# A change to a kernel

A Trainium2 kernel in raw Bass. Each change is traced through the code before it is run; then its result is given, and at the end why.

## The inputs

From the reference program:

~~~python
kernel_name = 'mk_conv_preact_d4_conv_nchw128_4a3cc7'
~~~

The reference program's inputs, by name, type and shape:

~~~text
x: float32 [8, 128, 64, 64]
L0_conv_conv_w: float32 [64, 64, 3, 3]
L0_conv_conv_b: float32 [64]
L0_conv_expand_w: float32 [64, 128]
L0_conv_concat_w: float32 [128, 64]
L0_conv_concat_b: float32 [64]
L0_conv_ln_g: float32 [64]
L0_conv_ln_b: float32 [64]
L0_conv_in_w: float32 [64, 256]
L0_conv_in_b: float32 [256]
L0_conv_conv1d_w: float32 [3, 128]
L0_conv_conv1d_b: float32 [128]
L0_conv_xproj_w: float32 [128, 36]
L0_conv_dt_w: float32 [4, 128]
L0_conv_dt_b: float32 [128]
L0_conv_A_log: float32 [128, 16]
L0_conv_D_ssm: float32 [128]
L0_conv_out_w: float32 [128, 64]
L0_conv_out_b: float32 [64]
L1_conv_w_down: float32 [128, 128, 9]
L1_conv_w_up: float32 [128, 128, 9]
L1_conv_w_right: float32 [128, 128, 9]
L1_conv_w_left: float32 [128, 128, 9]
L2_conv_w1: float32 [128, 128, 5, 1]
L2_conv_w3: float32 [128, 1, 3, 1]
L2_conv_w4: float32 [128, 3, 1, 8]
L3_conv_offset_w: float32 [27, 128, 3, 3]
L3_conv_offset_b: float32 [27]
L3_conv_dcn_w: float32 [128, 128, 3, 3]
L3_conv_dcn_b: float32 [128]
L3_conv_gamma: float32 [128]
L3_conv_beta: float32 [128]
~~~

## The kernel

This version passes the check below. Parts that the changes do not touch are left out, as marked.

~~~python
from contextlib import ExitStack
import concourse.bass as bass
import numpy as np
from concourse import mybir
F32 = mybir.dt.float32
F32R = mybir.dt.float32r
U32 = mybir.dt.uint32
ALU = mybir.AluOpType
ACT = mybir.ActivationFunctionType
AX_X = mybir.AxisListType.X
P = 128
B, H, W = 8, 64, 64
HW = H * W
CH = 512
NCH = HW // CH
# ... lines 16 to 23 left out
CREDIT = 32
def after(eng, sem, k, lag=0):
    eng.wait_ge(sem, k + (1 + CREDIT - lag))
def apart(eng, passed):
    eng.sem_inc(passed, 1)
def host_constants():
    ident = np.eye(P, dtype=np.float32)
    group_mean = np.kron(np.eye(P // 4), np.full((4, 4), 0.25)).astype(np.float32)
# ... lines 32 to 39 left out
    small = np.concatenate([ident, group_mean, mean64, centre, pick], axis=1)
# ... lines 41 to 47 left out
def group_norm_scales(nc, ctx_outer, G, summed=False):
    with ExitStack() as ctx:
# ... lines 50 to 56 left out
        S = done * (B + 8)
        G.gn_done += 1
        with nc.Block() as block:
            @block.vector
            def _(dve):
# ... lines 62 to 90 left out
            def _(pe):
                pe.wait_ge(s_step, S + B + 3)
                nc.tensor.matmul(ps[:].rearrange("p a b -> p (a b)"), G.group_mean, moments[:].rearrange("p a b -> p (a b)"),
                                 start=True, stop=True).then_inc(s_ps, 1)
            @block.scalar
            def _(act):
                act.wait_ge(s_step, S + B + 6)
                nc.scalar.activation(mv[:, :, 0], mean[:, 1, :], ACT.Sqrt, bias=G.eps5[:, 0:1]).then_inc(s_std, 1)
def layer1(nc, G, outer, x1_dram):
# ... lines 100 to 103 left out
    with ExitStack() as ctx:
# ... lines 105 to 136 left out
        with nc.Block() as block:
            @block.sync
            def _(sp):
# ... lines 140 to 150 left out
            def _(pool):
# ... lines 152 to 164 left out
            def _(act):
# ... lines 166 to 212 left out
            def _(pe):
# ... lines 214 to 229 left out
            def _(dve):
# ... lines 231 to 262 left out
class Layer2Weights:
# ... lines 264 to 266 left out
        self.G = G
        G.w7, G.edge, G.w4 = sb(outer, "l2_w7", [P, K7, P]), sb(outer, "l2_edge", [P, 4, P]), sb(outer, "l2_w4", [P, GT, P])
# ... lines 269 to 277 left out
    def make(self, pool):
# ... lines 279 to 295 left out
        for e, (a, b1) in enumerate([(0, 3), (0, 4), (2, 0), (2, 1)]):
# ... lines 297 to 301 left out
def load_images_and_weights(nc, G, T, x_dram, clear):
    with ExitStack() as ctx:
# ... lines 304 to 321 left out
        with nc.Block() as block:
            @block.gpsimd
            def _(pool):
# ... lines 325 to 334 left out
            def _(sp):
# ... lines 336 to 358 left out
            def _(pe):
# ... lines 360 to 370 left out
            def _(act):
# ... lines 372 to 374 left out
            def _(dve):
# ... lines 376 to 414 left out
        with nc.Block() as block:
            @block.sync
            def _(sp):
# ... lines 418 to 421 left out
def layer0(nc, G, x_dram, x1_dram, c_dram):
# ... lines 423 to 427 left out
    with ExitStack() as ctx:
# ... lines 429 to 485 left out
        s.B, s.dA, s.U, s.S, s.HC, s.sum = (sem(n) for n in ("B", "dA", "U", "S", "HC", "sum"))
# ... lines 487 to 538 left out
        def front_act(g, b, c, what):
# ... lines 540 to 605 left out
            if what == "round B, C":
# ... lines 607 to 609 left out
                act.wait_ge(s.c_stored, 16 * g + (16 + CREDIT - 32))
# ... lines 611 to 650 left out
        def program(eng, at, chunk, front, finish, before=lambda: None):
# ... lines 652 to 673 left out
        with nc.Block() as block:
            @block.sync
            def _(sp):
# ... lines 677 to 702 left out
                def spread_C(g, c):
# ... lines 704 to 706 left out
                    sp.wait_ge(s.c_stored, 16 * g + (16 + CREDIT))
# ... lines 708 to 738 left out
                for q in credited:
                    sp.sem_inc(q, CREDIT)
# ... lines 741 to 762 left out
            def _(pe):
# ... lines 764 to 788 left out
                def chunk(g, b, c, prev, parts_ahead):
                    tap = taps(g, c)
                    for n in range(NS):
# ... lines 792 to 801 left out
                        for _ in range(CONV_AT.get(n, 0)):
# ... lines 803 to 811 left out
            def _(act):
# ... lines 813 to 853 left out
            def _(pool):
# ... lines 855 to 870 left out
                        parts_ahead(n)
                program(pool, POOL_AT, chunk, front_pool, result)
            @block.vector
            def _(dve):
                def gated(g, c):
                    after(dve, s.sum, NS * g + NS - 1)
                    after(dve, s.sz, g)
                    dve.tensor_tensor(sz[:, c % 4, :], pY[:], sz[:, c % 4, :], ALU.mult).then_inc(s.y, 1)
                def chunk(g, b, c, prev, parts_ahead):
                    def product(n):
                        m = NS * g + n
                        after(dve, s.B, m)
                        if n == 0:
                            after(dve, s.dtx, g)
                        dve.tensor_tensor(pB[:, n % NB, :], dtx[:, c % 2, :], pB[:, n % NB, :], ALU.mult).then_inc(s.U, 1)
                    product(0)
                    for n in range(NS):
                        m = NS * g + n
                        if n + 1 < NS:
                            product(n + 1)
                        after(dve, s.U, m)
                        after(dve, s.dA, m)
                        if n % 4 == 0:
                            after(dve, s.HC, m + 3, NS)
                        dve.tensor_tensor_scan(h[:, n, :], dA[:, n % NDA, :], pB[:, n % NB, :],
                                               T.zero[:, 0:1] if c == 0 else h[:, n, CH - 1:CH],
                                               ALU.mult, ALU.add).then_inc(s.S, 1)
                        if prev and n == 2:
                            gated(*prev[0::2])
                        parts_ahead(n)
                def finish(g, b, c):
                    gated(g, c)
                program(dve, DVE_AT, chunk, front_dve, finish)
def layers2_and_3(nc, G, x1_dram, x3_dram, out):
    E = W + 1
    NT = CH // P
    NG = TAPS * NT
    DEEP = 3
    BEHIND = 2
    RING, ring = DEEP * NT, G.ring
    assert RING == G.RING
    GN = 11
    NM = 13
    NO = 3 * TAPS
    QUAD, QUADS = 32, P // 32
    NCLEAR = -(-E * 2 * P // ((RING - HW // (4 * P)) * 4 * P))
    SPAN = 2 * P
    ROUNDS = E * E // SPAN + 1
    TILES = 4
    IMAGE_STORES = [len(range(i, ROUNDS, TILES)) for i in range(TILES)]
    IMAGE_STORES[(ROUNDS - 1) % TILES] += 1
    assert E * E == (ROUNDS - 1) * SPAN + P + 1 and ROUNDS % 2 == 1
    LU = GT + K7
    L_PE, L_ROWS, L_GATE, L_UPDATE = {}, {}, {}, {}
    for i in range(NCH):
        for j in range(LU):
            L_PE.setdefault(1 + (LU * i + j) // 3, []).append((i, j))
        L_ROWS[LU * i // 3] = i
# ... lines 929 to 935 stand in the diff
    FIRST_CHUNK_AT = T_AT + 6 + len(STEPS)
    T_PE, T_ROWS, T_OFFS, T_TURN, T_MASK, T_INDEX = {}, {}, {}, {}, {}, {}
    for i in range(NCH):
        at = T_AT + NT * i
        for j in range(TAPS):
            T_PE.setdefault(at + (0, 2, 3)[j // QUADS], []).append((i, j))
        T_ROWS[at - 1] = i
        T_OFFS[at + 4] = i
        T_TURN[at + 5] = i
        T_MASK[at + 6] = i
# ... lines 946 to 956 stand in the diff
        def sem(name):
            return ctx.enter_context(nc.semaphore(name))
        table = G.table
        base = sb("d_base", [P, 2, NCH, NG])
        off_w = sb("d_off_w", [P, TAPS + 1, QUAD])
        off_b = sb("d_off_b", [P, 1])
        dcn_w = sb("d_dcn_w", [P, TAPS, P])
        vecs = sb("d_vecs", [P, 3])
        w7, edge, w4 = G.w7, G.edge, G.w4
        s_const, s_zero, s_border = sem("d_constants"), sem("d_zeros"), sem("d_border_zeroed")
        with ExitStack() as ctx2:
            def sb2(name, shape, dt=F32):
                return ctx2.enter_context(nc.sbuf_tensor(name, shape, dt))
            def bank(name, shape):
                return ctx2.enter_context(nc.psum_tensor(name, shape, F32))
            xn2 = sb2("l2_xn", [P, 2, ROWS + 2 * PADH, WP])
            gate = sb2("l2_gate", [P, CH])
            zero = sb2("d_zero", [P, PADH * WP])
            st3 = sb2("d_stats", [P, NCH * 6])
            mv3 = sb2("d_mv", [P, 2])
            mom, gm = sb2("d_moments", [P, 2]), sb2("d_group_moments", [P, 2])
            t3 = sb2("d_gn_tmp", [P, 2])
            norms = sb2("d_norms", [P, 2, 2])
            x1 = gate
            xn = sb2("d_xn", [P, 2, (ROWS + 3) * E + 2])
            om_s = sb2("d_om", [P, CH])
            tT = sb2("d_tT", [P, 2, 4 * P])
            mask = sb2("d_mask", [P, NG])
            V, F, T1 = (sb2(f"d_{n}", [P, 2, NG]) for n in ("V", "F", "T1"))
            I = sb2("d_I", [P, 2, NG], mybir.dt.int32)
            WT = sb2("d_WT", [P, 2, 2, NG])
            J = sb2("d_J", [P, NG])
            tb = sb2("d_table_base", [P, 1])
            IDX = sb2("d_idx", [P, NCH, NG], U32)
            W4 = sb2("d_w4", [P, NCH, NG * 4])
            idx_now = sb2("d_idx_now", [P, 2, NG], U32)
            w_now = sb2("d_w_now", [P, 2, NG * 4])
            R = sb2("d_mix", [P, 3, NT, P])
            samp = sb2("d_samp", [P, 3, CH])
# ... lines 996 to 1001 stand in the diff
            ps_out = bank("d_ps_out", [P, CH])
            s_offs = sem("d_offsets_out")
            s_omT = sem("d_offsets_turned")
            s_tabT = sem("d_table_turned")
            s_tT = sem("d_table_tile_out")
            s_tab = [sem(f"d_table_stored{i}") for i in range(TILES)]
            s_math = sem("d_index_steps")
            s_mix, s_acc = sem("d_mixed"), sem("d_mix_steps")
            s_turn = sem("d_samples_turned")
            s_samp = sem("d_samples_out")
            s_dcn = sem("d_taps_summed")
            s_out = sem("d_output_kept")
            s_xn2, s_t4, s_gate = sem("c_xn_ready"), sem("c_gate_summed"), sem("c_gate_copied")
            s_t3, s_prod, s_x, s_st2 = sem("c_conv_done"), sem("c_product"), sem("c_x_updated"), sem("c_stats")
            s_add, s_st1 = sem("c_x1_added"), sem("c_x1_stats")
            s_gn, s_gm, s_sd = sem("d_gn_steps"), sem("d_gn_moments"), sem("d_gn_deviation")
            s_xn, s_conv, s_mask = sem("d_xn_ready"), sem("d_offsets_summed"), sem("d_mask")
            credited = (s_offs, s_omT, s_tabT, s_tT, s_math, s_mix, s_turn, s_samp, s_dcn, s_out, s_xn2, s_t4, s_gate,
                        s_t3, s_prod, s_x, s_st2, s_add, s_st1, s_gn, s_gm, s_sd, s_xn, s_conv, s_mask)
            s_x3 = sem("c_x3_stored")
            s_x1 = sem("c_x1_landed")
            def table_tile(s, m):
                if s.sampling or m % TILES < 2:
                    return tT[:, m % 2, :]
                return samp[:, m % 2, :]
            def table_bank(s, m):
                return ps_b if s.sampling or m % 2 == 0 else ps_s[0]
            s_wnow, s_inow, s_r0, s_st = sem("d_w_now"), sem("d_idx_now"), sem("d_corner0"), sem("d_stats")
            s_passed, s_passed_dve, s_passed_act = (sem(f"d_waits_passed{n}") for n in ("", "_dve", "_act"))
            s_land = [sem(f"d_tap_landed{i}") for i in range(DEEP)]
            s_tb = sem("d_table_base_set")
            XV = G.X[:].rearrange("p b (h w) -> p b h w", h=H)
            XF = G.X[:].rearrange("p b f -> p (b f)")
            SF = G.stats[:].rearrange("p b c s -> p (b c) s")
            SI = G.stats[:].rearrange("p b c s -> p b (c s)")
            class Pass:
                def __init__(self, p, sampling=True, preparing=True, first=False, adding=True):
                    self.p, self.sampling, self.preparing, self.first = p, sampling, preparing, first
                    self.adding = preparing and adding
                    self.q = p + 1
                def ahead(self, at, n):
                    if self.preparing and n in at:
                        return self.q, at[n]
                    if self.sampling and n + ALL in at:
                        return self.p, at[n + ALL]
                    return None
            def passes(eng, image, end=lambda: None):
                image(Pass(-1, sampling=False))
                image(Pass(0, first=True))
                with eng.Fori(1, B - 2) as p:
                    image(Pass(p))
                image(Pass(B - 2, adding=False))
                image(Pass(B - 1, preparing=False))
                end()
            with nc.Block() as block:
                @block.sync
                def _(sp):
# ... lines 1059 to 1063 left out
                    for s in credited:
                        sp.sem_inc(s, CREDIT)
# ... lines 1066 to 1075 left out
                    def image(s):
# ... lines 1077 to 1084 left out
                        if s.adding:
                            load_x1(q + 1, 0)
                        flat = table[q % 2]
                        for m in range(ROUNDS):
                            if s.adding and m in X1_LOAD:
                                load_x1(q + 1, X1_LOAD[m])
# ... lines 1091 to 1105 left out
                def _(pool):
# ... lines 1107 to 1111 left out
                    def image(s):
# ... lines 1113 to 1120 left out
                        for c in range(NCH):
# ... lines 1122 to 1124 left out
                            for k in range(TAPS):
                                after(pool, s_mix, TAPS * gG + k, DEEP)
                                apart(pool, s_passed)
                                for m in range(NT * k, NT * k + NT):
# ... lines 1129 to 1133 left out
                @block.scalar
                def _(act):
                    act.wait_ge(s_zero, 4)
                    def rows(dst, ready, p, c, above, below, side, scale, bias):
                        top, bottom = c == 0, c == NCH - 1
                        for r, k in ((0, above if top else 0), (above + ROWS, below if bottom else 0)):
                            if k:
                                act.activation(dst[:, r:r + k, :], zero[:, 0:k * dst.shape[2]].rearrange("p (h w) -> p h w", h=k),
                                               ACT.Copy)
                        lo = above if top else 0
                        n = above + ROWS + below - lo - (below if bottom else 0)
                        first = ROWS * c + lo - above
                        apart(act, s_passed_act)
                        act.activation(dst[:, lo:lo + n, side:side + W], XV[:, p, first:first + n, :],
                                       ACT.Identity, bias=bias, scale=scale).then_inc(ready, 1)
                    def keep_samples(gG, k):
                        after(act, s_turn, TAPS * gG + k)
                        after(act, s_dcn, TAPS * gG + k, 3)
                        act.activation(samp[:, k % 3, :], ps_s[k % 3][:].rearrange("p t c -> p (t c)"),
                                       ACT.Copy).then_inc(s_samp, 1)
                    def keep_output(gG):
                        act.wait_ge(s_dcn, TAPS * gG + (TAPS + CREDIT))
                        apart(act, s_passed_act)
                        act.activation(XF[:, bass.ds(CH * gG, CH)], ps_out[:], ACT.Identity,
                                       bias=vecs[:, 0:1]).then_inc(s_out, 1)
                    def sample(s, c, k):
                        gG = NCH * s.p + c
                        if k == 0:
                            act.wait_ge(s_wnow, gG + 1)
                            if c == 0:
                                act.wait_ge(s_x3, 16 * s.p + 16)
                        act.wait_ge(s_land[k % DEEP], 16 * NT * (TAPS // DEEP) * gG + 16 * NT * (k // DEEP + 1))
                        after(act, s_turn, TAPS * gG + k, 3)
                        for t in range(NT):
                            m = NT * k + t
                            r0 = act.activation(R[:, k % 3, t, :], ring[:, m % RING, 0:P], ACT.Copy,
                                                scale=w_now[:, c % 2, 4 * m:4 * m + 1])
                        r0.then_inc(s_r0, 1)
                        if k >= BEHIND:
                            keep_samples(gG, k - BEHIND)
                        elif not (s.first and c == 0):
                            keep_samples(gG - 1, k - BEHIND + TAPS)
                        if k == BEHIND and not (s.first and c == 0):
                            keep_output(gG - 1)
                    def deviation(q, which):
                        after(act, s_gn, GN * (2 * q + which) + 8)
                        act.activation(t3[:, 1:2], t3[:, 0:1], ACT.Sqrt, bias=G.eps5[:, 0:1]).then_inc(s_sd, 1)
                    def prepare(s, n):
                        if s.preparing:
                            q = s.q
                            if n in L_ROWS:
                                i = L_ROWS[n]
                                after(act, s_t3, NCH * q + i, 2)
                                if i == 0:
                                    after(act, s_gn, GN * 2 * q + (GN - 1))
                                rows(xn2[:, i % 2, :, :], s_xn2, q, i, PADH, PADH, PADW, norms[:, 0, 0:1], norms[:, 0, 1:2])
                            if n in L_GATE:
                                gL = NCH * q + L_GATE[n]
# ... lines 1192 to 1200 stand in the diff
                            gT = NCH * q + i
                            if i == 0:
                                after(act, s_gn, GN * 2 * q + (2 * GN - 1))
                                if not s.sampling:
                                    act.wait_ge(s_const, 16 * 7)
                                    act.wait_ge(s_border, 32)
                            after(act, s_conv, gT, 2)
                            rows(xn[:, i % 2, 0:(ROWS + 3) * E].rearrange("p (h w) -> p h w", w=E), s_xn, q, i, 2, 1, 1,
                                 norms[:, 1, 0:1], norms[:, 1, 1:2])
                        if s.preparing and n in T_TILE:
                            q, m = s.q, T_TILE[n]
                            after(act, s_tabT, ROUNDS * q + m)
                            before = m - (2 if s.sampling else TILES)
                            if before >= 0:
                                act.wait_ge(s_tab[before % TILES], 16 * IMAGE_STORES[before % TILES] * q + 16 * (before // TILES + 1))
                            act.activation(table_tile(s, m), table_bank(s, m)[:].rearrange("p t c -> p (t c)"), ACT.Copy).then_inc(s_tT, 1)
                        if s.ahead(T_OFFS, n):
                            q, i = s.ahead(T_OFFS, n)
                            gT = NCH * q + i
                            after(act, s_conv, gT)
                            after(act, s_omT, gT, 1)
                            act.activation(om_s[:], ps_a[:], ACT.Identity, bias=off_b[:, 0:1]).then_inc(s_offs, 1)
                        if s.ahead(T_MASK, n):
                            q, i = s.ahead(T_MASK, n)
                            gT = NCH * q + i
                            after(act, s_omT, gT)
                            act.wait_ge(s_math, NM * gT + CREDIT)
                            act.activation(mask[:].rearrange("p (k t) -> p k t", t=NT),
                                           ps_om[:, :, 2 * TAPS:].rearrange("p t k -> p k t"),
                                           ACT.Sigmoid).then_inc(s_mask, 1)
                    def image(s):
                        for n in range(ALL):
                            if s.sampling:
                                sample(s, n // TAPS, n % TAPS)
                            prepare(s, n)
                    def end():
                        for k in range(TAPS - BEHIND, TAPS):
                            keep_samples(B * NCH - 1, k)
                        keep_output(B * NCH - 1)
                    deviation(0, 0)
                    passes(act, image, end=end)
                @block.tensor
                def _(pe):
                    def contract(gG, k):
                        pe.wait_ge(s_samp, TAPS * gG + (k + 1 + CREDIT))
                        if k == 0:
                            pe.wait_ge(s_out, gG + CREDIT)
                        pe.matmul(ps_out[:], dcn_w[:, k, :], samp[:, k % 3, :], start=(k == 0),
                                  stop=(k == TAPS - 1)).then_inc(s_dcn, 1)
                    def gate_tap(q, i, k):
                        gL = NCH * q + i
                        if k == 0:
                            after(pe, s_xn2, gL)
                            after(pe, s_gate, gL, 1)
                            if i == 0:
                                after(pe, s_tT, ROUNDS * q, 1)
                        mm = pe.matmul(ps_b[:].rearrange("p t (h w) -> p (t h) w", w=W), w4[:, k, :],
                                       xn2[:, i % 2, PADH:PADH + ROWS, 2 * k:2 * k + W], start=(k == 0), stop=(k == GT - 1))
                        if k == GT - 1:
                            mm.then_inc(s_t4, 1)
                    def column_tap(q, i, j):
                        gL = NCH * q + i
                        o3 = ps_a[:].rearrange("p (h w) -> p h w", w=W)
                        if j == 0:
                            after(pe, s_prod, gL, 1)
                            if i == 0:
                                after(pe, s_offs, NCH * q, 1)
                        if j == K7 - 1:
                            for at, first, row in ((0, 0, 0), (NCH - 1, 2, ROWS - 1)):
                                if i == at:
                                    for e in range(2):
                                        y = PADH + (e if at == 0 else ROWS - 2 + e)
                                        pe.matmul(o3[:, row, :], edge[:, first + e, :], xn2[:, i % 2, y, PADW:PADW + W],
                                                  start=False, stop=False, skip_group_check=True)
                        mm = pe.matmul(o3, w7[:, j, :], xn2[:, i % 2, j:j + ROWS, PADW:PADW + W],
                                       start=(j == 0), stop=(j == K7 - 1), skip_group_check=True)
                        if j == K7 - 1:
                            mm.then_inc(s_t3, 1)
                    def turn_table(s, q, m):
                        i = min(m // 2, NCH - 1)
                        after(pe, s_tT, ROUNDS * q + m, 1 if s.sampling else 2)
                        if m == 2 * i:
                            after(pe, s_xn, NCH * q + i)
                        if m == 0:
                            after(pe, s_gate, NCH * q + (NCH - 1))
                        each = 2 if m < ROUNDS - 1 else 1
                        for later in range(2):
                            for dy in range(2):
                                first = SPAN * m - E * (ROWS * i - 1) + E * dy + later
                                turned = pe.transpose(table_bank(s, m)[:, 2 * later + dy, :],
                                                      xn[:, i % 2, first:first + each * (P - 1) + 1:each], G.ident)
                        turned.then_inc(s_tabT, 1)
                    def offset_tap(q, i, tap):
                        gT = NCH * q + i
                        if tap == 0:
                            after(pe, s_xn, gT)
                            after(pe, s_offs, gT, 1)
                            if i == 0:
                                after(pe, s_prod, NCH * q + (NCH - 1))
                        ki, kj = tap // 3, tap % 3
                        at = E * (1 + ki) + kj
                        quad = tap % QUADS
                        mm = pe.matmul(ps_a[QUAD * quad:QUAD * (quad + 1), :], off_w[:, tap, :],
                                       xn[:, i % 2, at:at + ROWS * E].rearrange("p (h w) -> p h w", w=E)[:, :, 0:W],
                                       start=(tap < QUADS), stop=(tap + QUADS >= TAPS))
                        if tap == TAPS - 1:
                            mm.then_inc(s_conv, 1)
                    def sample(s, c, k):
                        gG = NCH * s.p + c
                        pe.wait_ge(s_samp, TAPS * gG + (k - 3 + 1 + CREDIT))
                        after(pe, s_mix, TAPS * gG + k)
                        for t in range(NT):
                            turned = pe.transpose(ps_s[k % 3][:, t, :], R[:, k % 3, t, :], G.ident)
                        turned.then_inc(s_turn, 1)
                        if k >= BEHIND:
                            contract(gG, k - BEHIND)
                        elif not (s.first and c == 0):
# ... lines 1318 to 1324 stand in the diff
                                if j < GT:
                                    gate_tap(s.q, i, j)
# ... lines 1327 to 1336 stand in the diff
                            if n in T_TABLE:
                                turn_table(s, s.q, T_TABLE[n])
                            for i, tap in T_PE.get(n, ()):
                                offset_tap(s.q, i, tap)
                        if s.ahead(T_TURN, n):
                            q, i = s.ahead(T_TURN, n)
# ... lines 1343 to 1350 stand in the diff
                            turned.then_inc(s_omT, 1)
                    def image(s):
                        for n in range(ALL):
                            if s.sampling:
                                sample(s, n // TAPS, n % TAPS)
                            prepare(s, n)
                    group_moments(0, 0)
                    def end():
                        for k in range(TAPS - BEHIND, TAPS):
                            contract(B * NCH - 1, k)
                    passes(pe, image, end=end)
                @block.vector
                def _(dve):
                    def update(q, i):
                        gL = NCH * q + i
                        after(dve, s_t3, gL)
                        after(dve, s_gate, gL)
                        dve.tensor_tensor(gate[:], ps_a[:], gate[:], ALU.mult).then_inc(s_prod, 1)
                        after(dve, s_prod, gL)
                        if i + 1 < NCH:
                            after(dve, s_xn2, gL + 1)
                        apart(dve, s_passed_dve)
                        x = G.X[:, q, CH * i:CH * (i + 1)]
                        dve.tensor_tensor(x, x, gate[:], ALU.add).then_inc(s_x, 1)
                        after(dve, s_x, gL)
                        apart(dve, s_passed_dve)
                        dve.bn_stats(SF[:, gL, :], x).then_inc(s_st2, 1)
                    def add_x1(q, i):
                        gA = NCH * q + i
                        x = XF[:, bass.ds(CH * gA, CH)]
                        if not (isinstance(q, int) and q == 0):
                            dve.wait_ge(s_x1, 16 * gA + (16 - 16 * NCH))
                            apart(dve, s_passed_dve)
                            dve.tensor_tensor(x, x, x1[:], ALU.add).then_inc(s_add, 1)
                        after(dve, s_add, gA)
                        apart(dve, s_passed_dve)
                        dve.bn_stats(SF[:, gA, :], x).then_inc(s_st1, 1)
                    def image_norm(q, which, first, last):
                        step_0, norm = GN * (2 * q + which), norms[:, which, :]
                        def do(step, make, alone=False):
                            if not first <= step < last:
                                return
                            after(dve, s_gn, step_0 + step, 1)
                            if alone:
                                apart(dve, s_passed_dve)
                            make().then_inc(s_gn, 1)
                        if first == 0:
                            after(dve, (s_st1, s_st2)[which], NCH * q + (NCH - 1))
                        do(0, lambda: dve.tensor_scalar(st3[:], SI[:, q, :], 1.0, None, ALU.mult), True)
                        do(1, lambda: dve.bn_aggr(mv3[:], st3[:]), True)
                        do(2, lambda: dve.tensor_copy(mom[:, 0:1], mv3[:, 0:1]))
                        do(3, lambda: dve.tensor_tensor(t3[:, 0:1], mv3[:, 0:1], mv3[:, 0:1], ALU.mult))
# ... lines 1403 to 1409 stand in the diff
                        if first == 9:
                            after(dve, s_sd, 2 * q + which)
                        do(9, lambda: dve.reciprocal(norm[:, 0:1], t3[:, 1:2]))
                        do(10, lambda: dve.scalar_tensor_tensor(norm[:, 1:2], gm[:, 0:1], -1.0, norm[:, 0:1], ALU.mult, ALU.mult))
                    def next_table(s):
                        dve.wait_ge(s_math, NM * NCH * s.q + CREDIT)
                        dve.tensor_scalar(tb[:], tb[:], -1.0, float(E * E + 1), ALU.mult, ALU.add).then_inc(s_tb, 1)
                        dve.wait_ge(s_tb, s.q)
                        apart(dve, s_passed_dve)
                    def indices(q, i, first, last):
                        gT = NCH * q + i
                        def do(step, make):
                            if not first <= step < last:
                                return
                            dve.wait_ge(s_math, NM * gT + (step + CREDIT))
                            make().then_inc(s_math, 1)
                        if first == 0:
                            after(dve, s_mask, gT)
                        do(0, lambda: dve.tensor_tensor(V[:].rearrange("p a (k t) -> p a k t", t=NT),
                                                        ps_om[:, :, 0:2 * TAPS].rearrange("p t (k a) -> p a k t", a=2),
                                                        base[:, :, i, :].rearrange("p a (k t) -> p a k t", t=NT), ALU.add))
                        do(1, lambda: dve.tensor_scalar(V[:], V[:], 0.0, float(H + 1), ALU.max, ALU.min))
                        do(2, lambda: dve.tensor_copy(I[:], V[:]))
                        do(3, lambda: dve.tensor_copy(F[:], I[:]))
                        do(4, lambda: dve.tensor_tensor(T1[:], F[:], V[:], ALU.is_gt))
                        do(5, lambda: dve.tensor_tensor(F[:], F[:], T1[:], ALU.subtract))
                        do(6, lambda: dve.tensor_scalar(F[:], F[:], float(H), None, ALU.min))
                        do(7, lambda: dve.tensor_tensor(WT[:, :, 1, :], V[:], F[:], ALU.subtract))
                        do(8, lambda: dve.tensor_scalar(WT[:, :, 0, :], WT[:, :, 1, :], -1.0, 1.0, ALU.mult, ALU.add))
                        do(9, lambda: dve.scalar_tensor_tensor(J[:], F[:, 0, :], float(E), F[:, 1, :], ALU.mult, ALU.add))
                        do(10, lambda: dve.tensor_scalar(IDX[:, i, :], J[:], tb[:, 0:1], None, ALU.add))
                        do(11, lambda: dve.tensor_tensor(WT[:, 0, :, :], WT[:, 0, :, :],
                                                         mask[:].unsqueeze(1).to_broadcast([P, 2, NG]), ALU.mult))
                        do(12, lambda: dve.tensor_tensor(
                            W4[:, i, :].rearrange("p (n x y) -> p n x y", x=2, y=2),
                            WT[:, 1, :, :].rearrange("p x n -> p n x").unsqueeze(3).to_broadcast([P, NG, 2, 2]),
                            WT[:, 0, :, :].rearrange("p y n -> p n y").unsqueeze(2).to_broadcast([P, NG, 2, 2]),
                            ALU.mult))
                    def next_chunk(p, c):
                        gG = NCH * p + c
                        dve.wait_ge(s_math, NM * gG + (NM + CREDIT))
                        dve.tensor_copy(idx_now[:, c % 2, :], IDX[:, c, :]).then_inc(s_inow, 1)
                        dve.tensor_copy(w_now[:, c % 2, :], W4[:, c, :]).then_inc(s_wnow, 1)
                    def statistics(gG):
                        dve.wait_ge(s_out, gG + (1 + CREDIT))
                        apart(dve, s_passed_dve)
                        dve.bn_stats(SF[:, gG, :], XF[:, bass.ds(CH * gG, CH)]).then_inc(s_st, 1)
                    def sample(s, c, k):
                        gG = NCH * s.p + c
                        if k == 0:
                            dve.wait_ge(s_wnow, gG + 1)
                        after(dve, s_mix, TAPS * gG + k, 1)
                        dve.wait_ge(s_r0, TAPS * gG + (k + 1))
                        first = NT * (TAPS * c + k)
                        for corner in range(1, 4):
                            for t in range(NT):
                                m = NT * k + t
                                if corner > 1 and t % 2 == 0:
                                    dve.wait_ge(s_acc, first + 2 * (corner - 2) + t // 2 + 1)
                                mixed = dve.scalar_tensor_tensor(
                                    R[:, k % 3, t, :] if corner == 3 else acc[:, t, :],
                                    ring[:, m % RING, corner * P:(corner + 1) * P],
                                    w_now[:, c % 2, 4 * m + corner:4 * m + corner + 1],
                                    R[:, k % 3, t, :] if corner == 1 else acc[:, t, :],
                                    ALU.mult, ALU.add)
                                if corner < 3 and t % 2 == 1:
                                    mixed.then_inc(s_acc, 1)
                        mixed.then_inc(s_mix, 1)
                        if k == BEHIND + 2 and not (s.first and c == 0):
                            statistics(gG - 1)
                        if k == 5 and (s.preparing or c + 1 < NCH):
                            next_chunk(*((s.p, c + 1) if c + 1 < NCH else (s.q, 0)))
                    def prepare(s, n):
                        if s.preparing:
                            if s.sampling and n == 2 * TAPS:
# ... lines 1485 to 1491 stand in the diff
                                    image_norm(s.q + 1, 0, *steps)
                            if s.adding and n in ADD_AT:
                                add_x1(s.q + 1, ADD_AT[n])
                        if s.ahead(T_INDEX, n):
                            q, (i, steps) = s.ahead(T_INDEX, n)
                            if not s.sampling and (i, steps) == (0, STEPS[0]):
                                dve.wait_ge(s_const, 16 * 7)
                                dve.wait_ge(s_zero, 4)
                            indices(q, i, *steps)
                        if not s.sampling and n == FIRST_CHUNK_AT:
                            next_chunk(0, 0)
                    def image(s):
                        for n in range(ALL):
                            if s.sampling:
                                sample(s, n // TAPS, n % TAPS)
                            prepare(s, n)
                        if s.sampling:
                            dve.wait_ge(s_acc, NG * NCH)
# ... lines 1510 to 1516 stand in the diff
        HB = HW // 2
        mv = sb("b_mv", [P, 2])
        std = sb("b_std", [P, 1])
        scale, shift = sb("b_scale", [P, 1]), sb("b_shift", [P, 1])
        x3 = sb("b_x3", [P, 4, HB])
        z = sb("b_z", [P, 2, HB])
        s_step, s_std, s_z, s_y = (sem(n) for n in ("b_step", "b_std_done", "b_z", "b_y"))
        s_x3 = [sem(f"b_x3_landed{i}") for i in range(4)]
        s_sum, s_stored = sem("b_sum"), sem("b_stored")
        with nc.Block() as block:
            @block.vector
            def _(dve):
                dve.bn_aggr(mv[:], G.stats[:].rearrange("p b c s -> p (b c s)")).then_inc(s_step, 1)
                dve.wait_ge(s_std, 1)
                dve.reciprocal(scale[:], std[:]).then_inc(s_step, 1)
                dve.wait_ge(s_step, 2)
                dve.tensor_tensor(scale[:], scale[:], vecs[:, 1:2], ALU.mult).then_inc(s_step, 1)
                dve.wait_ge(s_step, 3)
                dve.tensor_tensor(mv[:, 1:2], mv[:, 0:1], scale[:], ALU.mult).then_inc(s_step, 1)
                dve.wait_ge(s_step, 4)
                dve.tensor_tensor(shift[:], vecs[:, 2:3], mv[:, 1:2], ALU.subtract).then_inc(s_step, 1)
                for n in range(2 * B):
                    b, h = n // 2, n % 2
                    dve.wait_ge(s_z, n + 1)
                    x = G.X[:, b, h * HB:(h + 1) * HB]
                    dve.scalar_tensor_tensor(x, z[:, n % 2, :], 0.1, z[:, n % 2, :], ALU.mult, ALU.max).then_inc(s_y, 1)
                    dve.wait_ge(s_y, n + 1)
                    dve.wait_ge(s_x3[n % 4], 16 * (n // 4 + 1))
                    dve.tensor_tensor(x, x, x3[:, n % 4, :], ALU.add).then_inc(s_sum, 1)
            @block.scalar
            def _(act):
                act.wait_ge(s_step, 1)
                act.activation(std[:], mv[:, 1:2], ACT.Sqrt, bias=G.eps5[:, 0:1]).then_inc(s_std, 1)
                act.wait_ge(s_step, 5)
                for n in range(2 * B):
                    b, h = n // 2, n % 2
                    if n >= 2:
                        act.wait_ge(s_y, n - 1)
                    act.activation(z[:, n % 2, :], G.X[:, b, h * HB:(h + 1) * HB], ACT.Identity,
                                   bias=shift[:, 0:1], scale=scale[:, 0:1]).then_inc(s_z, 1)
            @block.gpsimd
            def _(pool):
                for n in range(2 * B):
                    b, h = n // 2, n % 2
                    if n >= 4:
                        pool.wait_ge(s_sum, n - 3)
                    pool.dma_start(x3[:, n % 4, :], x3_dram[b][:, h * HB:(h + 1) * HB]).then_inc(s_x3[n % 4], 16)
            @block.sync
            def _(sp):
                for n in range(2 * B):
                    b, h = n // 2, n % 2
                    sp.wait_ge(s_sum, n + 1)
                    sp.dma_start(out[b][:, h * HB:(h + 1) * HB], G.X[:, b, h * HB:(h + 1) * HB]).then_inc(s_stored, 16)
                sp.wait_ge(s_stored, 16 * 2 * B)
def build_program(nc, d, out):
    class G:
        pass
    G.d = d
# ... lines 1575 to 1577 left out
    with ExitStack() as ctx:
        def sb(name, shape, dt=F32):
            return ctx.enter_context(nc.sbuf_tensor(name, shape, dt))
        G.X = sb("X", [P, B, HW])
        G.stats = sb("stats", [P, B, NCH, 6])
        G.sums = sb("sums", [P, B, 2, NCH])
        G.small = sb("small", [P, 4 * P + 32])
        G.ident = G.small[:, 0:P]
        G.group_mean = G.small[:, P:2 * P]
        G.mean64 = G.small[:, 2 * P:3 * P]
        G.centre = G.small[:, 3 * P:4 * P]
        G.pick = G.small[:, 4 * P:4 * P + 32]
        G.eps5 = sb("eps5", [P, 1])
        G.rstd = sb("rstd", [P, B])
        G.shift = sb("shift", [P, B])
        G.gn_sems = [ctx.enter_context(nc.semaphore(n)) for n in ("gn_step", "gn_group_moments", "gn_std")]
        G.gn_done = 0
        G.KEEP, G.NI, G.RING = 2, 4, 12
        G.x_landed = [ctx.enter_context(nc.semaphore(f"x_landed{b}")) for b in range(B)]
# ... lines 1597 to 1657 left out
~~~

## The check

Each version is built for the chip and then run in the instruction-level simulator with its race detector on. The run must end, and the outputs must be finite and agree with the reference within bounds. A version can fail by a data race, a semaphore race, a deadlock, NaN or inf, wrong values, a read of memory that it has not written, or a refusal by the build. The simulator fills memory that was never written with NaN and refuses most reads of bytes that still belong to an earlier tile. The race detector takes semaphore waits and drains, with what follows from them, as order. Queue order serves between TensorE's matmuls and transposes, except in the row-tile case below; on another engine it does not order a compute instruction's write after an earlier compute instruction's read, whatever the distance. It also counts as data races, when nothing orders them, two engines on one PSUM bank and 32-partition quadrant, reads included; two matmuls from different row tiles of one tiling mode into one bank and quadrant; and two Pool instructions in which different Q7 cores both read or both write the same 16 partitions, the cores being counted from each operand's start partition. A wait on an engine's compute instruction covers its earlier compute instructions. Most reads of SBUF or PSUM bytes last written under another tensor's name are refused, padding included.

## Change 1, to the kernel above

~~~diff
--- before.py
+++ after.py
@@ -929,7 +929,7 @@
         L_GATE[2 + (LU * i + GT - 1) // 3] = i
         L_UPDATE[2 + (LU * i + LU - 1) // 3] = i
     NORM_AT = max(L_UPDATE)
-    T_AT = NORM_AT + 4
+    T_AT = NORM_AT + 6
     STEPS = ((0, 5), (5, 9), (9, NM))
     T_TABLE = {T_AT + 2 * m: m for m in range(ROUNDS)}
     T_TILE = {at + 1: m for at, m in T_TABLE.items()}
@@ -946,11 +946,11 @@
         for n, steps in enumerate(STEPS):
             T_INDEX[at + 6 + n] = (i, steps)
     ALL = NCH * TAPS
-    NORM_STEPS = ((0, 5), (5, 9), (9, GN))
-    ADD_AT = {T_AT - 1 + 5 * i: i for i in range(NCH)}
-    X1_LOAD = {max(0, 5 * i - 6) // 2: i for i in range(1, NCH)}
-    FIRST_NORM_AT = max(T_INDEX) + 1
-    assert max(ADD_AT) < FIRST_NORM_AT and FIRST_NORM_AT + 2 < ALL
+    NORM_STEPS = ((0, (0, 5)), (2, (5, 9)), (3, (9, GN)))
+    ADD_AT = {T_AT + NT * i: i for i in range(NCH)}
+    X1_LOAD = {max(0, NT * i - 4) // 2: i for i in range(1, NCH)}
+    FIRST_NORM_AT = max(T_MASK)
+    assert max(ADD_AT) < FIRST_NORM_AT and max(FIRST_NORM_AT + 3, max(T_TABLE) + 3, max(T_INDEX)) < ALL
     with ExitStack() as ctx:
         def sb(name, shape, dt=F32):
             return ctx.enter_context(nc.sbuf_tensor(name, shape, dt))
@@ -996,6 +996,7 @@
             ps_a = bank("l_ps_a", [P, CH])
             ps_b = bank("l_ps_b", [P, NT, P])
             ps_c = bank("l_ps_c", [P, CH])
+            ps_moments = (ps_c[:, 0:2], ps_a[:, 0:2])
             ps_om = ps_c[:, 0:NT * NO].rearrange("p (t o) -> p t o", o=NO)
             acc = bank("d_acc", [P, NT, P])
             ps_s = [bank(f"d_ps_s{i}", [P, NT, P]) for i in range(3)]
@@ -1192,9 +1193,9 @@
                                 after(act, s_t4, gL)
                                 after(act, s_x, gL, 1)
                                 act.activation(gate[:], ps_b[:].rearrange("p t c -> p (t c)"), ACT.Copy).then_inc(s_gate, 1)
-                            if n == NORM_AT + 2:
+                            if n == NORM_AT + 3:
                                 deviation(q, 1)
-                            if s.adding and n == FIRST_NORM_AT + 2:
+                            if s.adding and n == FIRST_NORM_AT + 3:
                                 deviation(q + 1, 0)
                         if s.ahead(T_ROWS, n):
                             q, i = s.ahead(T_ROWS, n)
@@ -1318,7 +1319,7 @@
                             contract(gG - 1, k - BEHIND + TAPS)
                     def group_moments(q, which):
                         after(pe, s_gn, GN * (2 * q + which) + 4)
-                        pe.matmul(ps_c[:, 0:2], G.group_mean, mom[:], start=True, stop=True).then_inc(s_gm, 1)
+                        pe.matmul(ps_moments[which], G.group_mean, mom[:], start=True, stop=True).then_inc(s_gm, 1)
                     def prepare(s, n):
                         if s.preparing:
                             for i, j in L_PE.get(n, ()):
@@ -1327,10 +1328,10 @@
                                 else:
                                     column_tap(s.q, i, j - GT)
                             if n == NORM_AT + 1:
-                                pe.wait_ge(s_math, NM * NCH * s.q + CREDIT)
                                 group_moments(s.q, 1)
                             if s.adding and n == FIRST_NORM_AT + 1:
-                                pe.wait_ge(s_math, NM * NCH * s.q + NM * NCH + CREDIT)
+                                after(pe, s_mask, NCH * s.q + (NCH - 1))
+                                pe.wait_ge(s_math, NM * NCH * s.q + (NM * (NCH - 1) + 1 + CREDIT))
                                 group_moments(s.q + 1, 0)
                             if n == T_AT and not s.sampling:
                                 pe.wait_ge(s_const, 16 * 7)
@@ -1343,8 +1344,6 @@
                             gT = NCH * q + i
                             after(pe, s_offs, gT)
                             pe.wait_ge(s_math, NM * gT + CREDIT)
-                            if i == 0:
-                                after(pe, s_gn, GN * 2 * q + (GN + 8))
                             for t in range(NT):
                                 turned = pe.matmul(ps_om[:, t, :], om_s[:, t * P:(t + 1) * P], off_w[:, TAPS, 0:NO],
                                                    start=True, stop=True)
@@ -1403,7 +1402,7 @@
                         do(4, lambda: dve.tensor_tensor(mom[:, 1:2], mv3[:, 1:2], t3[:, 0:1], ALU.add))
                         if first == 5:
                             after(dve, s_gm, 2 * q + which)
-                        do(5, lambda: dve.tensor_copy(gm[:], ps_c[:, 0:2]))
+                        do(5, lambda: dve.tensor_copy(gm[:], ps_moments[which]))
                         do(6, lambda: dve.tensor_tensor(mv3[:, 0:1], gm[:, 0:1], gm[:, 0:1], ALU.mult))
                         do(7, lambda: dve.tensor_copy(mv3[:, 1:2], gm[:, 1:2]))
                         do(8, lambda: dve.tensor_tensor(t3[:, 0:1], mv3[:, 1:2], mv3[:, 0:1], ALU.subtract))
@@ -1485,7 +1484,7 @@
                                 next_table(s)
                             if n in L_UPDATE:
                                 update(s.q, L_UPDATE[n])
-                            for later, steps in enumerate(NORM_STEPS):
+                            for later, steps in NORM_STEPS:
                                 if n == NORM_AT + later:
                                     image_norm(s.q, 1, *steps)
                                 if s.adding and n == FIRST_NORM_AT + later:
@@ -1510,7 +1509,7 @@
                             dve.sem_inc(s_acc, -NG * NCH)
                     for i in range(NCH):
                         add_x1(0, i)
-                    for steps in NORM_STEPS:
+                    for _, steps in NORM_STEPS:
                         image_norm(0, 0, *steps)
                     passes(dve, image, end=lambda: statistics(B * NCH - 1))
                     dve.wait_ge(s_st, B * NCH)
~~~

### Trace

1. The hunks in order.
- `T_AT` moves from `NORM_AT + 4` to `NORM_AT + 6`, so every table, offset, mask and index slot moves by 2.
- `NORM_STEPS` gets explicit delays 0, 2, 3. `ADD_AT`, `X1_LOAD` and `FIRST_NORM_AT` move, and the assert changes. These touch `x1` (= `gate`) and `s_x1`, `s_add`.
- `ps_moments = (ps_c[:, 0:2], ps_a[:, 0:2])`: two PSUM views.
- ScalarE `deviation` calls go from +2 to +3 (`t3`, `s_sd`).
- `group_moments` writes `ps_moments[which]`.
- TensorE loses the `s_math` wait before `group_moments(s.q, 1)`. Before `group_moments(s.q + 1, 0)` the full wait becomes `s_mask` plus a shorter `s_math`.
- The turn of offsets loses its `i == 0` wait on `s_gn`.
- Step 5 copies from `ps_moments[which]`.
- Two loops unpack the new `NORM_STEPS`.

2. Numbers. NCH = 8, NT = 4, TAPS = 9, ALL = 72, E = 65, ROUNDS = 4225//256 + 1 = 17. `K7` and `GT` are defined in left-out lines. The old assert `FIRST_NORM_AT + 2 < ALL`, with FIRST_NORM_AT = T_AT + 37, forces old T_AT <= 32, so NORM_AT <= 28. LU = 10 gives NORM_AT = 2 + 79//3 = 28, the tightest case. Then T_AT = 34, `T_TABLE` is 34..66, `T_MASK` max is 34+28+6 = 68, `T_INDEX` max is 70, and `ADD_AT` is 34, 38, ..., 62. FIRST_NORM_AT = 68. The assert compares 62 < 68 and max(71, 69, 70) < 72. Both hold, and a smaller NORM_AT only adds slack.

3. Are slots lost past 71? The largest used are DVE index slot 70, norm slot 71 and `deviation` at 71. None wraps. `NORM_AT + 3` = 31 comes before the ScalarE rows at 33.

4. `ps_a` as moments bank, which = 1. VectorE at n = 28 runs `update(q, 7)`, which reads `ps_a`, then steps 0 to 4. TensorE at n = 29 waits `after(pe, s_gn, GN * (2 * q + which) + 4)`, hence step 4 and everything earlier on VectorE, including the product read. `L_PE` ends at 27, so no column tap is open in the bank. ScalarE reads of `ps_a` for the previous image's offsets ended before `column_tap` i = 0, which waits `after(pe, s_offs, NCH * q, 1)`. The write is ordered.

5. Could an offset tap overwrite `ps_a[:, 0:2]` before step 5 reads it at n = 30? `offset_tap` tap 0 waits `s_xn` for gT. That came from ScalarE `rows`, issued for i = 0 after `after(act, s_gn, GN * 2 * q + (2 * GN - 1))`, the last norm step. Step 5 is before that, so the chain closes. It also keeps the two engines off the bank together. The next `start=True` clears bits, and nothing accumulates on the moments.

6. The removed `s_math` wait at n = 29 protected the old write into `ps_c`. The write is now in `ps_a`. The remaining `ps_c` writers are the turns, which keep `pe.wait_ge(s_math, NM * gT + CREDIT)`, and the moments of norm 0.

7. `ps_c`, which = 0, TensorE n = 69. Readers of `ps_om` are VectorE index step 0 and the ScalarE Sigmoid. The new waits are `s_mask` at index 8q+7, i.e. the Sigmoid of chunk 7 is complete, and `s_math` >= 13·8q + 13·7 + 1 + 32, i.e. step 0 of chunk 7 is complete. Steps 1 to 12 read `V`, `F`, `I`, `T1`, `WT`, `mask`, `J`, `tb`, never PSUM. The weaker wait is therefore enough. The last turn is at n = 67 on the same TensorE.

8. Is the `ps_c` moment read before the next overwrite? VectorE copies it at n = 70 after `after(dve, s_gm, 2 * q + which)`. For image 1, norm 0, that is index 2, and the third `s_gm` increment is exactly that matmul: (0,0), (0,1), (1,0). The next turn is at n = 39 of the following pass. The removed `s_gn` wait there is replaced in effect twice. TensorE's own `group_moments(q, 1)` had waited for `s_gn` index 11(2q+1)+4, beyond norm 0's step 5 at 22q+5, and `s_offs` descends from `s_xn`. The question closes at `after(pe, s_gn, ...)` in `group_moments`.

9. Deadlock around n = 68..71? VectorE 68 runs norm steps 0..4, then index steps 0..4 of chunk 7, which need `s_mask`. ScalarE mask at 68 needs the turn (TensorE 67) and chunk 6 indices, done at VectorE 34+24+8 = 66. TensorE 69 needs the VectorE 68 and ScalarE 68 work. VectorE 70 needs `s_gm` from TensorE 69. ScalarE 71 needs step 8 from VectorE 70. VectorE 71 needs `s_sd` from ScalarE 71, whose `sample(71)` asks only for `s_turn` of 68 and, in `keep_samples`, of 69. TensorE's sample at 69 needs the VectorE mix of 69. No arrow points forward.

10. Around n = 28..31: VectorE 28, TensorE 29, VectorE 30, ScalarE 31, VectorE 31. ScalarE `sample` 31, which supplies `s_r0`, comes before its `prepare` 31, so VectorE can reach its norm step. No cycle.

11. `X1_LOAD` is {0:1, 2:2, 4:3, ..., 12:7}, with seven distinct keys, so no chunk is dropped; chunk 0 is loaded ahead of the loop. The load of chunk i at m = 2(i-1) refills the single `gate` buffer. The body of `load_x1` is left out. Under the old keys the load for i also fell level with add i-1 (old add at T_AT+5i-6, m = (5i-6)//2), where a tile wait could not cover the VectorE read. The printed lines show no change to that guard.

12. If SP waits at m for add i-1, which is VectorE n = 34+2m, does ScalarE stall first? ScalarE tile m+2 at 34+2m+5 needs store m. VectorE at 34+2m needs ScalarE only through its sample of 34+2m, where the latest tile is m-1, needing store m-3. Those stores precede the SP wait. VectorE's add i at 34+4i needs the load at m = 2i-2, and SP gets there after tile 2i-3 at n = 34+4i-5. Both directions close. Pass -1 waits four tiles back, which is looser.

13. Buffer `gate` in the next image: ScalarE writes it after `s_t4`, whose xn2 rows waited for norm 0's last step, later than all eight adds (62 < 68). Load of chunk 0 before the loop is unchanged, and its add moves one slot later.

14. Shared `mom`, `gm`, `mv3`, `t3`: every step waits one back on `s_gn`. Norm (q,1) ends at 31 and (q+1,0) starts at 68. `norms[:, 0, :]` is rewritten at 71. Its ScalarE readers end by slot 23, and `update` waited for `s_xn2`. `norms[:, 1, :]` is rewritten at 31; its readers ended at 61 of the previous pass, covered by that pass's `s_mask` wait.

15. `IDX`/`W4`: `next_chunk(p, c)` reads chunk c at n = 9c-4 (59 for c = 7), and image q writes it at 42+4c (70). Chunk 0 of q is written at 42 and copied at 68. In pass -1 `FIRST_CHUNK_AT` = 43, after slot 42. Good.

16. `xn` halves: turns of chunk i at 34+4i and 36+4i precede tap 8 at 37+4i, whose `s_conv` gates the refill. All moved together. The first-image loop `for _, steps` gives (0,5), (5,9), (9,11); `group_moments(0, 0)` and `deviation(0, 0)` match it. Last preparing pass: `adding=False` skips both norm 0 and its matmul, so the counts agree.

17. Weighing: no fault was found. The riskiest new access is the moment write into `ps_a[:, 0:2]`, closed before by `after(pe, s_gn, ... + 4)` and after by `s_xn` behind norm step 10. The shortened `ps_c` wait is closed by `s_mask` plus the `+ 1` of `s_math`. What remains open is only unseen lines such as `load_x1`. The forecast is a pass.

Verdict before the run: it passes the check (chance of passing: 90 in 100).

### Result

The version passed the check. It also gave the right result on a Trainium2 chip.

## Why change 1 passed

A near version failed with a data race:

~~~text
PsumBankConflict: PSUM bank conflict (core 0): PE WRITE(l_ps_c) and the earlier Activation READ(l_ps_c) both use PSUM bank 2, partitions 0-31, and nothing orders them: the earlier instruction is Activation instruction #3536 and engine PE is only synchronized with Activation instructions through #3534.
Prior Instruction I-15333 : ACT Activation wait:S[d_index_steps]>=110 out=[dt.float32@d_mask_set:[[36, 128], [1, 36]]] in=[dt.float32@l_ps_c_set+18:[[512, 128], [1, 9], [27, 4]], 0, 1, 0] func=ActivationFunctionType.Sigmoid  update:S[d_mask]++1
[cut]
~~~

From that version to this one:

~~~diff
--- before.py
+++ after.py
@@ -950,6 +950,6 @@
     ADD_AT = {T_AT + NT * i: i for i in range(NCH)}
     X1_LOAD = {max(0, NT * i - 4) // 2: i for i in range(1, NCH)}
-    FIRST_NORM_AT = max(ADD_AT) + 2
-    assert max(T_TABLE) + 3 < ALL and FIRST_NORM_AT + 3 < ALL
+    FIRST_NORM_AT = max(T_MASK)
+    assert max(ADD_AT) < FIRST_NORM_AT and max(FIRST_NORM_AT + 3, max(T_TABLE) + 3, max(T_INDEX)) < ALL
     with ExitStack() as ctx:
         def sb(name, shape, dt=F32):
@@ -997,5 +997,5 @@
             ps_b = bank("l_ps_b", [P, NT, P])
             ps_c = bank("l_ps_c", [P, CH])
-            ps_moments = ps_c[:, CH - 2:CH]
+            ps_moments = (ps_c[:, 0:2], ps_a[:, 0:2])
             ps_om = ps_c[:, 0:NT * NO].rearrange("p (t o) -> p t o", o=NO)
             acc = bank("d_acc", [P, NT, P])
@@ -1320,5 +1320,5 @@
                     def group_moments(q, which):
                         after(pe, s_gn, GN * (2 * q + which) + 4)
-                        pe.matmul(ps_moments, G.group_mean, mom[:], start=True, stop=True).then_inc(s_gm, 1)
+                        pe.matmul(ps_moments[which], G.group_mean, mom[:], start=True, stop=True).then_inc(s_gm, 1)
                     def prepare(s, n):
                         if s.preparing:
@@ -1331,4 +1331,6 @@
                                 group_moments(s.q, 1)
                             if s.adding and n == FIRST_NORM_AT + 1:
+                                after(pe, s_mask, NCH * s.q + (NCH - 1))
+                                pe.wait_ge(s_math, NM * NCH * s.q + (NM * (NCH - 1) + 1 + CREDIT))
                                 group_moments(s.q + 1, 0)
                             if n == T_AT and not s.sampling:
@@ -1401,5 +1403,5 @@
                         if first == 5:
                             after(dve, s_gm, 2 * q + which)
-                        do(5, lambda: dve.tensor_copy(gm[:], ps_moments))
+                        do(5, lambda: dve.tensor_copy(gm[:], ps_moments[which]))
                         do(6, lambda: dve.tensor_tensor(mv3[:, 0:1], gm[:, 0:1], gm[:, 0:1], ALU.mult))
                         do(7, lambda: dve.tensor_copy(mv3[:, 1:2], gm[:, 1:2]))
~~~

The place most easily broken is bank `ps_c`, which holds both `ps_om` and the moments of norm 0. The shortened guard before `group_moments(s.q + 1, 0)` is enough because PSUM readers of chunk 7's offsets are only two. The Sigmoid is covered by `after(pe, s_mask, NCH * s.q + (NCH - 1))`. Index step 0 is covered by the `s_math` wait ending in `+ 1 + CREDIT`. Steps 1 to 12 read no PSUM. The moments of norm 1 go to `ps_a`, whose last product read precedes norm step 4 on VectorE.

The near version kept both moments in `ps_c[:, CH - 2:CH]`. It set `FIRST_NORM_AT = max(ADD_AT) + 2` and had no such waits. Its message names the Sigmoid waiting for 110 = 13·6 + 32, so chunk 6 of image 0. The PE instruction is not named; it is likely `group_moments(1, 0)`. Its `s_gn` wait covers norm steps 0 to 4, which VectorE issues before that slot's index steps, so it does not cover this Sigmoid. The turn of chunk 7 does: it waits for 123.

Disjoint columns did not help. The message and the Trainium skill's page "PSUM — Partial Sum Buffer" both make bank × quadrant the unit, reads included.

The trace in hindsight. The forecast was right. Step 7 decided it, with steps 4 and 5 for `ps_a`.
Step 9: "asks only for s_turn of 68" and 69 is false: that slot also waits on `s_land` and on `s_dcn`, the contraction of tap 66. TensorE issues that at 68, so no cycle follows.
Step 13: "its add moves one slot later" is false: with LU = 10 it goes from 31 to 34, three slots.
Step 16: "turns of chunk i at 34+4i and 36+4i precede tap 8" misses chunk 7's third turn, m = 16 at 66, after tap 8 at 65. `after(act, s_tabT, ROUNDS * q + m)` covers it before the refill.
LU = 10 and the `load_x1` guard in steps 11 and 12 rest on left-out lines; the pass settles the guard for the simulator.

To carry over. When a small matmul result shares a PSUM bank and its slot or wait is changed, list every reader of the whole bank on each engine and check that the remaining waits cover the last one, since separate columns give no protection.
